# Segment softmax: the ScalarE schedule for exponentials and for turning the heads back into the attention buffer

A Trainium2 kernel in raw Bass, reviewed for correctness before it was run.

## The reference

~~~python
import numpy as np
import jax
import jax.numpy as jnp
def _softmax(x, axis=-1):
    return jax.nn.softmax(x, axis=axis)
def _gelu(x):
    return jax.nn.gelu(x, approximate=True)
def _silu(x):
    return jax.nn.silu(x)
def _sigmoid(x):
    return jax.nn.sigmoid(x)
def _layernorm(x, axis=-1, eps=1e-05):
    m = jnp.mean(x, axis=axis, keepdims=True)
    v = jnp.var(x, axis=axis, keepdims=True)
    return (x - m) / jnp.sqrt(v + eps)
def _scatter_add(tgt, idx, src, axis=0):
    return tgt.at[idx].add(src)
def _segment_sum(src, seg, n):
    return jax.ops.segment_sum(src, seg, n)
kernel_name = 'mk_gnn_resnorm_d2_gnn_r8_ada28f'
def setup_inputs(seed: int=0):
    np.random.seed(seed)
    _w = jnp.asarray
    def _rec_inputs():
        import jax
        import jax.numpy as jnp
        _gk = jax.random.key(seed)
        x = -0.0005121 + 1.001 * jax.random.normal(jax.random.fold_in(_gk, 1), (6250, 160), jnp.float32)
        _s = jax.random.randint(jax.random.fold_in(_gk, 2), (100000,), 0, 6250, jnp.int32)
        _d = jax.random.randint(jax.random.fold_in(_gk, 3), (100000,), 0, 6250, jnp.int32)
        _loop = jnp.arange(6250, dtype=jnp.int32)
        src = jnp.concatenate([_s, _d, _loop])
        dst = jnp.concatenate([_d, _s, _loop])
        _o = jnp.argsort(dst, stable=True)
        src = src[_o]
        dst = dst[_o]
        edge_attr_16 = jax.random.uniform(jax.random.fold_in(_gk, 12), (206250, 16), jnp.float32, 0.0, 1)
        edge_attr_4 = 0.000898722 + 1.00012 * jax.random.normal(jax.random.fold_in(_gk, 13), (206250, 4), jnp.float32)
        edge_attr_64 = 0.000152336 + 1.00009 * jax.random.normal(jax.random.fold_in(_gk, 14), (206250, 64), jnp.float32)
        return (x, src, dst, edge_attr_16, edge_attr_4, edge_attr_64)
    x, src, dst, edge_attr_16, edge_attr_4, edge_attr_64 = _rec_inputs()
    def _L0_gnn_setup():
        import jax, jax.numpy as jnp
        import numpy as np
        N, E = (2500, 40000)
        CS, CV = (64, 32)
        AS_, AV, H = (16, 8, 4)
        NB = 16
        SQRT3 = 1.7320508075688772
        SQRT2 = 1.4142135623730951
        EPS = 1e-05
        def _cg_tp(s, v, y0, y1, w_ss, w_sv, w_vs, w_vv0, w_vv1):
            out_s = jnp.concatenate([w_ss * s * y0[:, None], w_vv0 * (jnp.einsum('eci,ei->ec', v, y1) / SQRT3)], axis=-1)
            out_v = jnp.concatenate([(w_sv * s)[:, :, None] * y1[:, None, :], (w_vs * jnp.ones_like(v[..., 0]))[..., None] * v * y0[:, None, None], (w_vv1 * jnp.ones_like(v[..., 0]))[..., None] * (jnp.cross(v, y1[:, None, :]) / SQRT2)], axis=1)
            return (out_s, out_v)
        def _equiv_layernorm(s, v, gamma_s, beta_s, gamma_v):
            mu = jnp.mean(s, axis=-1, keepdims=True)
            var = jnp.var(s, axis=-1, keepdims=True)
            s_n = (s - mu) * jax.lax.rsqrt(var + EPS) * gamma_s + beta_s
            rms = jnp.sqrt(jnp.mean(jnp.sum(v * v, axis=-1), axis=-1, keepdims=True) + EPS)
            v_n = v / rms[..., None] * gamma_v[None, :, None]
            return (s_n, v_n)
        key = jax.random.key(seed)
        ks = jax.random.split(key, 26)
        def rn(k, shape, fan):
            return jax.random.normal(k, shape, jnp.float32) / np.sqrt(fan)
        D1S, D1V = (CS + CV, CS + 2 * CV)
        WN = 2 * CS + 3 * CV
        inp = {'node': jax.random.normal(ks[0], (N, CS + 3 * CV), jnp.float32), 'edge_index': jax.random.randint(ks[1], (2, E), 0, N, jnp.int64 if jax.config.jax_enable_x64 else jnp.int32), 'rbf': jax.random.uniform(ks[2], (E, NB), jnp.float32), 'rsh': jax.random.normal(ks[3], (E, 4), jnp.float32), 'gamma_s': jnp.ones((CS,), jnp.float32), 'beta_s': jnp.zeros((CS,), jnp.float32), 'gamma_v': jnp.ones((CV,), jnp.float32), 'Ws_src': rn(ks[4], (CS, CS), CS), 'Wv_src': rn(ks[5], (CV, CV), CV), 'Ws_dst': rn(ks[6], (CS, CS), CS), 'Wv_dst': rn(ks[7], (CV, CV), CV), 'W_rbf': rn(ks[8], (NB, WN), NB), 'W_alpha': rn(ks[9], (D1S, H * AS_), D1S), 'alpha_dot': rn(ks[10], (1, H, AS_), AS_), 'Ws_val': rn(ks[11], (D1S, CS), D1S), 'Wv_val': rn(ks[12], (D1V, CV), D1V), 'Wg': rn(ks[13], (CS, CV), CS), 'w2_ss': rn(ks[14], (CS,), 1), 'w2_sv': rn(ks[15], (CS,), 1), 'w2_vs': rn(ks[16], (CV,), 1), 'w2_vv0': rn(ks[17], (CV,), 1), 'w2_vv1': rn(ks[18], (CV,), 1), 'Ws_vlin': rn(ks[19], (D1S, H * AS_), D1S), 'Wv_vlin': rn(ks[20], (D1V, H * AV), D1V), 'Wps': rn(ks[21], (H * AS_, CS), H * AS_), 'Wpv': rn(ks[22], (H * AV, CV), H * AV)}
        return inp
    _L0_gnn_all = _L0_gnn_setup()
    _L0_gnn_in = {k: v for k, v in _L0_gnn_all.items() if k in ('gamma_s', 'beta_s', 'gamma_v', 'Ws_src', 'Wv_src', 'Ws_dst', 'Wv_dst', 'W_rbf', 'W_alpha', 'alpha_dot', 'Ws_val', 'Wv_val', 'Wg', 'w2_ss', 'w2_sv', 'w2_vs', 'w2_vv0', 'w2_vv1', 'Ws_vlin', 'Wv_vlin', 'Wps', 'Wpv')}
    del _L0_gnn_all
    def _L1_gnn_setup():
        import jax, jax.numpy as jnp
        import numpy as np
        N = 6250
        E = 62500
        MUL0 = 64
        MUL1 = 32
        DIM_KEY = 64
        WEIGHT_NUMEL = 64 + 64 + 32 + 32 + 32
        def _irreps_linear(s, v, w0, w1):
            so = s @ w0 * w0.shape[0] ** (-0.5)
            vo = jnp.einsum('nui,uv->nvi', v, w1) * w1.shape[0] ** (-0.5)
            return (so, vo)
        key = jax.random.key(seed)
        ks = jax.random.split(key, 12)
        x = jax.random.normal(ks[0], (N, MUL0 + 3 * MUL1), dtype=jnp.float32)
        edge_src = jax.random.randint(ks[1], (E,), 0, N, dtype=jnp.int32)
        edge_dst = jax.random.randint(ks[2], (E,), 0, N, dtype=jnp.int32)
        edge_query = jax.random.normal(ks[3], (E, DIM_KEY), dtype=jnp.float32)
        edge_sh = jax.random.normal(ks[4], (E, 4), dtype=jnp.float32)
        si_w0 = jax.random.normal(ks[5], (MUL0, MUL0), dtype=jnp.float32)
        si_w1 = jax.random.normal(ks[6], (MUL1, MUL1), dtype=jnp.float32)
        lin1_w0 = jax.random.normal(ks[7], (MUL0, MUL0), dtype=jnp.float32)
        lin1_w1 = jax.random.normal(ks[8], (MUL1, MUL1), dtype=jnp.float32)
        tp_weight = jax.random.normal(ks[9], (DIM_KEY, WEIGHT_NUMEL), dtype=jnp.float32)
        lin2_w0 = jax.random.normal(ks[10], (MUL0 + MUL1, MUL0), dtype=jnp.float32)
        lin2_w1 = jax.random.normal(ks[11], (MUL0 + MUL1, MUL1), dtype=jnp.float32)
        return {'x': x, 'edge_src': edge_src, 'edge_dst': edge_dst, 'edge_query': edge_query, 'edge_sh': edge_sh, 'si_w0': si_w0, 'si_w1': si_w1, 'lin1_w0': lin1_w0, 'lin1_w1': lin1_w1, 'tp_weight': tp_weight, 'lin2_w0': lin2_w0, 'lin2_w1': lin2_w1}
    _L1_gnn_all = _L1_gnn_setup()
    _L1_gnn_in = {k: v for k, v in _L1_gnn_all.items() if k in ('si_w0', 'si_w1', 'lin1_w0', 'lin1_w1', 'tp_weight', 'lin2_w0', 'lin2_w1')}
    del _L1_gnn_all
    return {'x': x, 'src': src, 'dst': dst, 'edge_attr_16': edge_attr_16, 'edge_attr_4': edge_attr_4, 'edge_attr_64': edge_attr_64, 'L0_gnn_gamma_s': _L0_gnn_in['gamma_s'], 'L0_gnn_beta_s': _L0_gnn_in['beta_s'], 'L0_gnn_gamma_v': _L0_gnn_in['gamma_v'], 'L0_gnn_Ws_src': _L0_gnn_in['Ws_src'], 'L0_gnn_Wv_src': _L0_gnn_in['Wv_src'], 'L0_gnn_Ws_dst': _L0_gnn_in['Ws_dst'], 'L0_gnn_Wv_dst': _L0_gnn_in['Wv_dst'], 'L0_gnn_W_rbf': _L0_gnn_in['W_rbf'], 'L0_gnn_W_alpha': _L0_gnn_in['W_alpha'], 'L0_gnn_alpha_dot': _L0_gnn_in['alpha_dot'], 'L0_gnn_Ws_val': _L0_gnn_in['Ws_val'], 'L0_gnn_Wv_val': _L0_gnn_in['Wv_val'], 'L0_gnn_Wg': _L0_gnn_in['Wg'], 'L0_gnn_w2_ss': _L0_gnn_in['w2_ss'], 'L0_gnn_w2_sv': _L0_gnn_in['w2_sv'], 'L0_gnn_w2_vs': _L0_gnn_in['w2_vs'], 'L0_gnn_w2_vv0': _L0_gnn_in['w2_vv0'], 'L0_gnn_w2_vv1': _L0_gnn_in['w2_vv1'], 'L0_gnn_Ws_vlin': _L0_gnn_in['Ws_vlin'], 'L0_gnn_Wv_vlin': _L0_gnn_in['Wv_vlin'], 'L0_gnn_Wps': _L0_gnn_in['Wps'], 'L0_gnn_Wpv': _L0_gnn_in['Wpv'], 'L1_gnn_si_w0': _L1_gnn_in['si_w0'], 'L1_gnn_si_w1': _L1_gnn_in['si_w1'], 'L1_gnn_lin1_w0': _L1_gnn_in['lin1_w0'], 'L1_gnn_lin1_w1': _L1_gnn_in['lin1_w1'], 'L1_gnn_tp_weight': _L1_gnn_in['tp_weight'], 'L1_gnn_lin2_w0': _L1_gnn_in['lin2_w0'], 'L1_gnn_lin2_w1': _L1_gnn_in['lin2_w1']}
def reference(x, src, dst, edge_attr_16, edge_attr_4, edge_attr_64, L0_gnn_gamma_s, L0_gnn_beta_s, L0_gnn_gamma_v, L0_gnn_Ws_src, L0_gnn_Wv_src, L0_gnn_Ws_dst, L0_gnn_Wv_dst, L0_gnn_W_rbf, L0_gnn_W_alpha, L0_gnn_alpha_dot, L0_gnn_Ws_val, L0_gnn_Wv_val, L0_gnn_Wg, L0_gnn_w2_ss, L0_gnn_w2_sv, L0_gnn_w2_vs, L0_gnn_w2_vv0, L0_gnn_w2_vv1, L0_gnn_Ws_vlin, L0_gnn_Wv_vlin, L0_gnn_Wps, L0_gnn_Wpv, L1_gnn_si_w0, L1_gnn_si_w1, L1_gnn_lin1_w0, L1_gnn_lin1_w1, L1_gnn_tp_weight, L1_gnn_lin2_w0, L1_gnn_lin2_w1):
    import jax
    import jax.numpy as jnp
    def _L0_gnn_ref(node, rbf, rsh, gamma_s, beta_s, gamma_v, Ws_src, Wv_src, Ws_dst, Wv_dst, W_rbf, W_alpha, alpha_dot, Ws_val, Wv_val, Wg, w2_ss, w2_sv, w2_vs, w2_vv0, w2_vv1, Ws_vlin, Wv_vlin, Wps, Wpv, edge_index):
        import jax, jax.numpy as jnp
        import numpy as np
        N, E = (2500, 40000)
        CS, CV = (64, 32)
        AS_, AV, H = (16, 8, 4)
        NB = 16
        SQRT3 = 1.7320508075688772
        SQRT2 = 1.4142135623730951
        EPS = 1e-05
        def _cg_tp(s, v, y0, y1, w_ss, w_sv, w_vs, w_vv0, w_vv1):
            out_s = jnp.concatenate([w_ss * s * y0[:, None], w_vv0 * (jnp.einsum('eci,ei->ec', v, y1) / SQRT3)], axis=-1)
            out_v = jnp.concatenate([(w_sv * s)[:, :, None] * y1[:, None, :], (w_vs * jnp.ones_like(v[..., 0]))[..., None] * v * y0[:, None, None], (w_vv1 * jnp.ones_like(v[..., 0]))[..., None] * (jnp.cross(v, y1[:, None, :]) / SQRT2)], axis=1)
            return (out_s, out_v)
        def _equiv_layernorm(s, v, gamma_s, beta_s, gamma_v):
            mu = jnp.mean(s, axis=-1, keepdims=True)
            var = jnp.var(s, axis=-1, keepdims=True)
            s_n = (s - mu) * jax.lax.rsqrt(var + EPS) * gamma_s + beta_s
            rms = jnp.sqrt(jnp.mean(jnp.sum(v * v, axis=-1), axis=-1, keepdims=True) + EPS)
            v_n = v / rms[..., None] * gamma_v[None, :, None]
            return (s_n, v_n)
        n = node.shape[0]
        e = rsh.shape[0]
        s = node[:, :CS]
        v = node[:, CS:].reshape(n, CV, 3)
        s_n, v_n = _equiv_layernorm(s, v, gamma_s, beta_s, gamma_v)
        src, dst = (edge_index[0], edge_index[1])
        msg_s = (s_n @ Ws_src)[src] + (s_n @ Ws_dst)[dst]
        msg_v = jnp.einsum('ncx,cd->ndx', v_n, Wv_src)[src] + jnp.einsum('ncx,cd->ndx', v_n, Wv_dst)[dst]
        y0, y1 = (rsh[:, 0], rsh[:, 1:4])
        w1 = rbf @ W_rbf
        m1_s, m1_v = _cg_tp(msg_s, msg_v, y0, y1, w1[:, :CS], w1[:, CS:2 * CS], w1[:, 2 * CS:2 * CS + CV], w1[:, 2 * CS + CV:2 * CS + 2 * CV], w1[:, 2 * CS + 2 * CV:])
        a = (m1_s @ W_alpha).reshape(e, H, AS_)
        a = jnp.where(a > 0, a, 0.2 * a)
        a = jnp.sum(a * alpha_dot, axis=-1, keepdims=True)
        amax = jax.ops.segment_max(a, dst, num_segments=n)
        amax = jnp.where(jnp.isfinite(amax), amax, 0.0)
        ex = jnp.exp(a - amax[dst])
        den = jax.ops.segment_sum(ex, dst, num_segments=n)
        alpha = ex / (den[dst] + 1e-16)
        val_s = m1_s @ Ws_val
        val_v = jnp.einsum('ecx,cd->edx', m1_v, Wv_val)
        val_v = val_v * jax.nn.sigmoid(val_s @ Wg)[..., None]
        val_s = jax.nn.sigmoid(val_s)
        m2_s, m2_v = _cg_tp(val_s, val_v, y0, y1, w2_ss, w2_sv, w2_vs, w2_vv0, w2_vv1)
        hs = (m2_s @ Ws_vlin).reshape(e, H, AS_)
        hv = jnp.einsum('ecx,cd->edx', m2_v, Wv_vlin).reshape(e, H, AV, 3)
        h = jnp.concatenate([hs, hv.reshape(e, H, AV * 3)], axis=-1)
        agg = jax.ops.segment_sum(alpha * h, dst, num_segments=n)
        agg_s = agg[:, :, :AS_].reshape(n, H * AS_)
        agg_v = agg[:, :, AS_:].reshape(n, H * AV, 3)
        out = node + jnp.concatenate([agg_s @ Wps, jnp.einsum('ncx,cd->ndx', agg_v, Wpv).reshape(n, CV * 3)], axis=-1)
        return out
    def _L1_gnn_ref(x, edge_src, edge_dst, edge_query, edge_sh, si_w0, si_w1, lin1_w0, lin1_w1, tp_weight, lin2_w0, lin2_w1):
        import jax, jax.numpy as jnp
        import numpy as np
        N = 6250
        E = 62500
        MUL0 = 64
        MUL1 = 32
        DIM_KEY = 64
        WEIGHT_NUMEL = 64 + 64 + 32 + 32 + 32
        def _irreps_linear(s, v, w0, w1):
            so = s @ w0 * w0.shape[0] ** (-0.5)
            vo = jnp.einsum('nui,uv->nvi', v, w1) * w1.shape[0] ** (-0.5)
            return (so, vo)
        n = x.shape[0]
        s_in = x[:, :MUL0]
        v_in = x[:, MUL0:].reshape(n, MUL1, 3)
        si_s, si_v = _irreps_linear(s_in, v_in, si_w0, si_w1)
        s_skip = jnp.concatenate([si_s, si_v.reshape(n, 3 * MUL1)], axis=1)
        h_s, h_v = _irreps_linear(s_in, v_in, lin1_w0, lin1_w1)
        es = h_s[edge_src]
        ev = h_v[edge_src]
        w = edge_query @ tp_weight
        w0, w1, w2a, w2b, w3 = (w[:, :64], w[:, 64:128], w[:, 128:160], w[:, 160:192], w[:, 192:224])
        sh_s = edge_sh[:, 0:1]
        sh_v = edge_sh[:, 1:4]
        out0 = w0 * es * sh_s
        out1 = (w1 * es)[:, :, None] * sh_v[:, None, :]
        out2 = 2.0 ** (-0.5) * (w2a * sh_s)[:, :, None] * ev + 0.5 * w2b[:, :, None] * jnp.cross(ev, sh_v[:, None, :])
        out3 = 3.0 ** (-0.5) * w3 * jnp.sum(ev * sh_v[:, None, :], axis=-1)
        edge_x = jnp.concatenate([out0, out1.reshape(-1, 3 * MUL0), out2.reshape(-1, 3 * MUL1), out3], axis=1)
        agg = jax.ops.segment_sum(edge_x, edge_dst, num_segments=n)
        a0 = agg[:, :64]
        a1 = agg[:, 64:256].reshape(n, 64, 3)
        a2 = agg[:, 256:352].reshape(n, 32, 3)
        a3 = agg[:, 352:384]
        scal = jnp.concatenate([a0, a3], axis=1) @ lin2_w0 * (MUL0 + MUL1) ** (-0.5)
        vec = jnp.einsum('nui,uv->nvi', jnp.concatenate([a1, a2], axis=1), lin2_w1) * (MUL0 + MUL1) ** (-0.5)
        conv_out = jnp.concatenate([scal, vec.reshape(n, 3 * MUL1)], axis=1)
        return s_skip + conv_out / 10.0
    edge_index = jnp.stack([src, dst])
    x = _layernorm(x + _L0_gnn_ref(x, edge_attr_16, edge_attr_4, L0_gnn_gamma_s, L0_gnn_beta_s, L0_gnn_gamma_v, L0_gnn_Ws_src, L0_gnn_Wv_src, L0_gnn_Ws_dst, L0_gnn_Wv_dst, L0_gnn_W_rbf, L0_gnn_W_alpha, L0_gnn_alpha_dot, L0_gnn_Ws_val, L0_gnn_Wv_val, L0_gnn_Wg, L0_gnn_w2_ss, L0_gnn_w2_sv, L0_gnn_w2_vs, L0_gnn_w2_vv0, L0_gnn_w2_vv1, L0_gnn_Ws_vlin, L0_gnn_Wv_vlin, L0_gnn_Wps, L0_gnn_Wpv, edge_index), axis=-1)
    x = _layernorm(x + _L1_gnn_ref(x, src, dst, edge_attr_64, edge_attr_4, L1_gnn_si_w0, L1_gnn_si_w1, L1_gnn_lin1_w0, L1_gnn_lin1_w1, L1_gnn_tp_weight, L1_gnn_lin2_w0, L1_gnn_lin2_w1), axis=-1)
    return x
_drawn_inputs = setup_inputs
def setup_inputs(seed=0):
    import zlib
    import numpy as np
    out = dict(_drawn_inputs(seed))
    spreads = {'L0_gnn_gamma_s': (1.0, 0.6), 'L0_gnn_beta_s': (0.0, 0.8), 'L0_gnn_gamma_v': (1.0, 0.6)}
    factors = {'L0_gnn_Wv_src': 2.714, 'L0_gnn_w2_vv1': 4.418}
    for name, (base, spread) in spreads.items():
        noise = np.random.default_rng([zlib.crc32(name.encode()), seed]).standard_normal(out[name].shape)
        drawn = base * np.exp(spread * noise) if base else spread * noise
        out[name] = jnp.asarray(drawn.astype(out[name].dtype))
    for name, factor in factors.items():
        out[name] = (out[name] * factor).astype(out[name].dtype)
    return out
~~~

## The kernel before

This version passed the check below.

Parts that the change does not touch are left out, as marked.

~~~python
from contextlib import ExitStack
import concourse.bass as bass
from concourse import mybir
import numpy as np
ALU = mybir.AluOpType
ACT = mybir.ActivationFunctionType
AX = mybir.AxisListType.X
F32 = mybir.dt.float32
I32 = mybir.dt.int32
P = 128
NODES = 6250
EDGES = 206250
CS, CV, H, AS, AV, NB = 64, 32, 4, 16, 8, 16
V3 = 3 * CV
C = CS + V3
BLOCKS = -(-NODES // P)
SUPER = -(-EDGES // 512) + (-(-EDGES // 512)) % 2
STEPS = SUPER + BLOCKS - 1
SCANG = -(-SUPER * 4 // P)
SCANT = SCANG * P
WY = 224
BIG = 1.5e38
FAR = 1 << 20
EPS = 1e-5
STEPS += STEPS % 2
LOADS = -(-STEPS // 8) * 8
PACK = [
# ... lines 28 to 36 left out
PLACE, PACKW = {}, 0
# ... lines 38 to 40 left out
FIRSTW = PLACE["iota"][1]
# ... lines 42 to 64 left out
def gnn(nc, io):
    tab_src = nc.dram_tensor("tab_src", [BLOCKS * P, C], F32).ap()
    tab_dst = nc.dram_tensor("tab_dst", [BLOCKS * P, C], F32).ap()
    tab_conv = nc.dram_tensor("tab_conv", [BLOCKS * P, C], F32).ap()
    h_dram = nc.dram_tensor("h_dram", [SUPER, P, 4 * C], F32).ap()
    with ExitStack() as top:
        pack = top.enter_context(nc.sbuf_tensor("pack_sb", [P, PACKW], F32))
        nodes = top.enter_context(nc.sbuf_tensor("nodes", [P, BLOCKS, C], F32))
        block128 = top.enter_context(nc.sbuf_tensor("block128", [P, STEPS], F32))
        step_s = top.enter_context(nc.sbuf_tensor("step_s", [P, LOADS], I32))
        step_b = top.enter_context(nc.sbuf_tensor("step_b", [P, STEPS], I32))
        yy = top.enter_context(nc.sbuf_tensor("yy", [P, 4 * SUPER], F32))
        psum = top.enter_context(nc.psum_tensor("psum", [P, 8, 512], F32))
# ... lines 78 to 85 left out
        with ExitStack() as mid:
            g["agg"] = mid.enter_context(nc.sbuf_tensor("agg0", [P, BLOCKS, C + H], F32))
            with ExitStack() as upper:
                g["alpha"] = upper.enter_context(nc.sbuf_tensor("alpha", [P, SCANT, H], F32))
                attention_edges(nc, g)
                g["dst_of"] = upper.enter_context(nc.sbuf_tensor("dst_of", [P, 4 * SUPER], I32))
                g["dst_in"] = upper.enter_context(nc.semaphore("dst_in"))
                segment_softmax(nc, g)
                attention_aggregate(nc, g)
            g["agg1"] = mid.enter_context(nc.sbuf_tensor("agg1", [P, BLOCKS, 384], F32))
# ... lines 96 to 99 left out
SEVENS = [(a, a + 7) for a in range(0, BLOCKS, 7)]
LATE0 = SEVENS[:-1] + [(42, 46), (46, 49)]
ARRIVALS = [(0, 3), (3, 7), (7, 21), (21, 49)]
def attention_input(nc, g):
# ... lines 104 to 108 left out
    with ExitStack() as ctx:
        def sb(name, shape, dt=F32):
            return ctx.enter_context(nc.sbuf_tensor(f"ai_{name}", shape, dt))
        def sem(name):
            return ctx.enter_context(nc.semaphore(f"ai_{name}"))
# ... lines 114 to 132 left out
        b_t, b_o = banks[0:2], banks[2:6]
        chunk_of = [c for c, (a, z) in enumerate(EARLY0) for _ in range(a, z)]
        rows = [t.rearrange("(b p) c -> p b c", p=P) for t in tables]
        with nc.Block() as block:
            @block.sync
            def _(sp):
# ... lines 139 to 141 left out
                sp.dma_start(yraw[:, :, :], io["yall"]).then_inc(y_in, 16)
                for c, (a, z) in enumerate(EARLY0):
                    cut = (a + z + 1) // 2
                    for lo, hi in ((a, cut), (cut, z)):
# ... lines 146 to 152 left out
            def _(act):
# ... lines 154 to 160 left out
                act.wait_ge(early, 32)
                for c, (a, z) in enumerate(EARLY0):
                    for b in range(a, z):
                        act.wait_ge(turned, b + 1)
# ... lines 165 to 180 left out
            def _(dve):
# ... lines 182 to 186 left out
                def norm(c, p):
# ... lines 188 to 194 left out
                    if p == 0:
                        for u, (lo, hi) in enumerate(ARRIVALS):
                            if lo <= a < hi:
                                dve.wait_ge(x_in[u], 16)
# ... lines 199 to 237 left out
                dve.tensor_scalar(g["step_b"][:, :], b_f[:, :], float(BLOCKS - 1), None, ALU.min)
                for c, (a, z) in enumerate(EARLY0):
                    n = z - a
                    for b in range(a, z):
# ... lines 242 to 305 left out
def attention_edges(nc, g):
    w, psum, banks, io = g["w"], g["psum"], g["banks"], g["io"]
    with ExitStack() as ctx:
        def sb(name, shape, dt=F32):
            return ctx.enter_context(nc.sbuf_tensor(f"ae_{name}", shape, dt))
        def sem(name):
            return ctx.enter_context(nc.semaphore(f"ae_{name}"))
# ... lines 313 to 359 left out
        with nc.Block() as block:
# ... lines 361 to 405 left out
            def _(dve):
# ... lines 407 to 412 left out
                def body(m):
                    t = m
                    if t.inside(SUPER):
# ... lines 416 to 420 left out
                        wait(dve, rest_done, t.n - 2)
                        for d, out in enumerate((diag[:, :, :, :], plus[:, :, :, :], minus)):
                            ins = dve.tensor_tensor(out, v, cyclic(ya, d), ALU.mult)
                        ins.then_inc(outer_done, 1)
# ... lines 425 to 466 left out
                    if t.inside(SUPER):
# ... lines 468 to 472 left out
                        dve.wait_ge(dot_done, last(t.n + 3, 1))
                        for d, out in enumerate((diag[:, :, 0:3, :], plus[:, :, :, :], minus)):
                            dve.tensor_tensor(out, here[:, :, 0:6:2, :], cyclic(yb, d), ALU.mult)
                        dve.wait_ge(yy_kept, t.n + 1)
# ... lines 477 to 549 left out
                    for i in range(2):
                        e = slice(P * (2 * half + i), P * (2 * half + i) + P)
                        pe.matmul(b_m[:, i, 0:200], first_t[0][:, e], w("m1_0"), start=True, stop=False)
                        pe.matmul(b_m[:, i, 200:296], first_t[1][:, e], w("m1_1"), start=False, stop=False)
                        ins = pe.matmul(b_m[:, i, 168:264], first_t[2][0:V3, e], w("m1_2"), start=False, stop=True)
                    ins.then_inc(pe_mapped, 1)
                def values_of(t, half):
                    wait(pe, values_kept, 2 * t.n + half)
                    for i in range(2):
                        e = slice(P * (2 * half + i), P * (2 * half + i) + P)
                        pe.matmul(b_h[:, i, 0:96], second_t[0][:, e], w("m2_0"), start=True, stop=False, skip_group_check=True)
                        pe.matmul(b_h[:, i, 96:192], second_t[1][:, e], w("m2_1"), start=False, stop=False, skip_group_check=True)
                        ins = pe.matmul(b_h[:, i, 32:P], second_t[2][:, e], w("m2_2"), start=False, stop=True, skip_group_check=True)
                    ins.then_inc(pe_values, 1)
                def body(m):
                    t = m + -1
                    if t.inside(SUPER):
                        pe.wait_ge(first_done, t.n + 1)
                        wait(pe, kept2, 3 * t.n - 7)
                        turn(t, 0)
                    t = m + -4
                    if t.inside(SUPER):
                        pe.wait_ge(kept2, 3 * t.n + 3)
                        values_of(t, 0)
                    t = m + -1
                    if t.inside(SUPER):
                        wait(pe, kept2, 3 * t.n - 6)
                        turn(t, 1)
                        pe.wait_ge(kept, 3 * t.n + 1)
                        turn(t, 2)
                    t = m + -4
                    if t.inside(SUPER):
                        values_of(t, 1)
                    t = m + -1
                    if t.inside(SUPER):
                        pe.wait_ge(kept, 3 * t.n + 3)
                        maps(t, 0)
                    t = m + -3
                    if t.inside(SUPER):
                        pe.wait_ge(bent_done, t.n + 1)
                        pe.wait_ge(scaled, t.n + 1)
                        pe.wait_ge(kept, last(3 * t.n + 8, 3))
                        turn2(t, 0)
                    t = m + 1
                    if t.inside(SUPER):
                        pe.wait_ge(spread, t.n + 1)
                        wait(pe, first_done, t.n)
                        for k in (0, 2, 1, 3):
                            q, half = slice(64 * (k // 2), 64 * (k // 2) + 64), WY * (k % 2)
                            ins = pe.matmul(b_w[:, k, :], rbfy[t.slot][q, :], w("wy")[q, half:half + WY], start=True, stop=True)
                        ins.then_inc(pe_weights, 1)
                    t = m + -3
                    if t.inside(SUPER):
                        pe.wait_ge(kept, last(3 * t.n + 9, 3))
                        turn2(t, 1)
                    t = m + -1
                    if t.inside(SUPER):
                        maps(t, 1)
                    t = m + -3
                    if t.inside(SUPER):
                        pe.wait_ge(kept2, 3 * t.n + 1)
                        turn2(t, 2)
                loop(pe, body, -1, SUPER + 4, SUPER, 4)
            @block.scalar
            def _(act):
                def keep_maps(t, half):
                    ks = slice(2 * half, 2 * half + 2)
                    act.wait_ge(pe_mapped, 2 * t.n + half + 1)
                    act.activation(mapped[t.slot][:, ks, 0:72], b_m[:, :, 0:72], ACT.Relu)
                    act.activation(gated[t.slot4][:, ks, 8:13:2, :], comps(b_m[:, :, 72:168]), ACT.Sigmoid)
                    act.activation(mapped[t.slot][:, ks, 72:200], b_m[:, :, 168:296], ACT.Copy).then_inc(mapped_kept, 1)
                def keep1(t, b):
                    rows = V3 if b == 2 else P
                    act.wait_ge(pe_turned, 3 * t.n + b + 1)
                    act.activation(first_t[b][0:rows, :], b_t[b % 2][0:rows, :], ACT.Copy).then_inc(kept, 1)
                def keep2(t, b):
                    act.wait_ge(pe_turned2, 3 * t.n + b + 1)
                    act.activation(second_t[b][:, :], b_t[(b + 1) % 2][:, :], ACT.Copy).then_inc(kept2, 1)
                def keep_values(t, half):
                    ks = slice(2 * half, 2 * half + 2)
                    act.wait_ge(pe_values, 2 * t.n + half + 1)
                    act.activation(values[t.slot][:, ks, :], b_h[:, :, 0:P], ACT.Copy)
                    act.activation(hout[t.slot4][:, ks, 0:CS], b_h[:, :, P:192], ACT.Copy).then_inc(values_kept, 1)
                def body(m):
                    t = m + -1
                    if t.inside(SUPER):
                        wait(act, pe_mapped, 2 * t.n)
                        keep1(t, 0)
                    t = m + -4
                    if t.inside(SUPER):
                        wait(act, values_done, t.n - 1)
                        wait(act, stored[t.slot4], 16 * t.quarter)
                        keep_values(t, 0)
                    t = m + -1
                    if t.inside(SUPER):
                        keep1(t, 1)
                        keep1(t, 2)
                    t = m + -4
                    if t.inside(SUPER):
                        keep_values(t, 1)
                    t = m + -1
                    if t.inside(SUPER):
                        wait(act, gate_done, t.n - 1)
                        wait(act, logit_done, t.n - 1)
                        wait(act, pe_turned2, 3 * t.n - 9)
                        keep_maps(t, 0)
                    t = m + -3
                    if t.inside(SUPER):
                        wait(act, pe_values, 2 * t.n)
                        keep2(t, 0)
                        act.wait_ge(logit_done, t.n + 1)
                        act.activation(g["alpha"][:, bass.ds(4 * t.n, 4), :].rearrange("p k h -> p (k h)"), logit[t.slot][:, :], ACT.Copy)\
                            .then_inc(logit_kept, 1)
                    t = m + -1
                    if t.inside(SUPER):
                        wait(act, outer2_done, t.n - 1)
                        act.activation(yy[t.slot][:, :], g["yy"][:, bass.ds(4 * t.n, 4)], ACT.Copy).then_inc(yy_kept, 1)
                    t = m + -3
                    if t.inside(SUPER):
                        keep2(t, 1)
                    t = m + -2
                    if t.inside(SUPER):
                        act.wait_ge(gate_done, t.n + 1)
                        act.wait_ge(late_in[t.slot4], 16 * (t.quarter + 1))
                        wait(act, pe_turned2, 3 * t.n - 3)
                        for k in range(4):
                            ins = act.activation(second[t.slot][:, k, 32:224].rearrange("p (b c) -> p b c", c=CV), gated[t.slot4][:, k, 0:12:2, :],
                                                 ACT.Identity, scale=y_late[t.slot4][:, k, 0:1])
                        ins.then_inc(scaled, 1)
                    t = m + -3
                    if t.inside(SUPER):
                        keep2(t, 2)
                    t = m + -1
                    if t.inside(SUPER):
                        keep_maps(t, 1)
                loop(act, body, 0, SUPER + 4, SUPER, 4)
def segment_softmax(nc, g):
    w, banks, io, alpha = g["w"], g["banks"], g["io"], g["alpha"]
    with ExitStack() as ctx:
        def sb(name, shape, dt=F32):
            return ctx.enter_context(nc.sbuf_tensor(f"sm_{name}", shape, dt))
        def sem(name):
            return ctx.enter_context(nc.semaphore(f"sm_{name}"))
        logit = sb("logit", [P, H, SCANT])
        forward = sb("forward", [P, H, SCANT])
        backward = alpha[:, :, :].rearrange("p t h -> p (t h)").rearrange("p (h t) -> p h t", h=H)
        dst = [sb(f"dst{i}", [P, SCANT], I32) for i in range(3)]
        gate = sb("gate", [P, 2, SCANT])
        whole4 = sb("whole4", [P, 2, H])
        reach = g["agg"][:, :, :].rearrange("p b c -> p (b c)")[:, 0:2 * SCANT].rearrange("p (d t) -> p d t", d=2)
        ends = sb("ends", [P, 2, H])
        rows = sb("rows", [H, 2, 2, P])
        carry = sb("carry", [H, 2, P + 2])
        first = sb("first", [P, 2, H])
        loaded, turned, kept, chain, ended, swapped, carried, returned, shifted, exped, back, back_kept = (
            sem(x) for x in ("loaded", "turned", "kept", "chain", "ended", "swapped", "carried", "returned",
                             "shifted", "exped", "back", "back_kept"))
        groups = [(h, j, min(4, SCANG - 4 * j)) for h in range(H) for j in range(-(-SCANG // 4))]
        by_group = alpha[:, :, :].rearrange("p (q g) h -> p h g q", g=SCANG)
        with nc.Block() as block:
            @block.sync
            def _(sp):
                for i in range(3):
                    sp.dma_start(dst[i][:, :], io["dst3"][i]).then_inc(loaded, 16)
                sp.dma_start(g["dst_of"][:, :], io["dst_of"]).then_inc(g["dst_in"], 16)
            @block.tensor
            def _(pe):
                for n, (h, j, cnt) in enumerate(groups):
                    wait(pe, kept, n - 3)
                    for i in range(cnt):
                        ins = pe.transpose(banks[n % 4][:, P * i:P * i + P], by_group[:, h, 4 * j + i, :], w("ident"))
                    ins.then_inc(turned, 1)
                for d in range(2):
                    pe.wait_ge(ended, d + 1)
                    pe.transpose(banks[4][0:H, 0:P], ends[:, d, :], w("ident"))
                    pe.transpose(banks[4][0:H, P:2 * P], whole4[:, d, :], w("ident")).then_inc(swapped, 1)
                    pe.wait_ge(carried, d + 1)
                    pe.transpose(banks[5][:, 0:H], carry[0:H, d, 2 * d:2 * d + P], w("ident")[0:H, 0:H]).then_inc(returned, 1)
                for n, (h, j, cnt) in enumerate(groups):
                    pe.wait_ge(exped, h + 1)
                    wait(pe, back_kept, n - 3)
                    for i in range(cnt):
                        at = P * (4 * j + i)
                        ins = pe.transpose(banks[n % 4][:, P * i:P * i + P], logit[:, h, at:at + P], w("ident"))
                    ins.then_inc(back, 1)
            @block.scalar
            def _(act):
                for n, (h, j, cnt) in enumerate(groups):
                    act.wait_ge(turned, n + 1)
                    act.activation(logit[:, h, 512 * j:512 * j + P * cnt], banks[n % 4][:, 0:P * cnt], ACT.Copy).then_inc(kept, 1)
                for h in range(H):
                    act.wait_ge(shifted, h + 1)
                    act.activation(logit[:, h, :], logit[:, h, :], ACT.Exp).then_inc(exped, 1)
                for n, (h, j, cnt) in enumerate(groups):
                    act.wait_ge(back, n + 1)
                    act.activation(by_group[:, h, 4 * j:4 * j + cnt, :],
                                   banks[n % 4][:, 0:P * cnt].rearrange("p (g q) -> p g q", q=P), ACT.Copy).then_inc(back_kept, 1)
            @block.vector
            def _(dve):
                links = [0]
                def link(ins):
                    links[0] += 1
                    ins.then_inc(chain, 1)
                    dve.wait_ge(chain, links[0])
                dve.memset(carry[:, :, :], -BIG)
                dve.wait_ge(loaded, 48)
                for d in range(2):
                    ins = dve.tensor_tensor(gate[:, d, :], dst[0][:, :], dst[1 + d][:, :], ALU.is_equal)
                link(ins)
                link(dve.tensor_scalar(gate[:, :, :], gate[:, :, :], 2 * BIG, -BIG, ALU.mult, ALU.add))
                def flip(x, d):
                    return x[:, ::-1] if d else x
                for d in range(2):
                    ins = dve.tensor_tensor_scan(flip(reach[:, d, :], d), flip(gate[:, d, :], d), flip(gate[:, d, :], d),
                                                 BIG, ALU.min, ALU.min)
                link(ins)
                for d, at in ((0, SCANT - 1), (1, 0)):
                    ins = dve.tensor_copy(whole4[:, d, :], reach[:, d, at:at + 1].to_broadcast([P, H]))
                link(ins)
                def scan(d, out, data, h):
                    return dve.tensor_tensor_scan(flip(out[:, h, :], d), flip(gate[:, d, :], d), flip(data[:, h, :], d),
                                                  -BIG, ALU.min, ALU.max)
                def carry_over(d):
                    dve.wait_ge(swapped, d + 1)
                    link(dve.tensor_copy(rows[:, d, :, :], banks[4][0:H, 0:2 * P].rearrange("p (a q) -> p a q", a=2)))
                    dve.tensor_tensor_scan(flip(carry[:, d, 1:P + 1], d), flip(rows[:, d, 1, :], d), flip(rows[:, d, 0, :], d),
                                           -BIG, ALU.min, ALU.max).then_inc(carried, 1)
                def take(d):
                    dve.wait_ge(returned, d + 1)
                    link(dve.tensor_copy(first[:, d, :], banks[5][:, 0:H]))
                def reached(d, h):
                    return dve.scalar_tensor_tensor(backward[:, h, :], reach[:, d, :], first[:, d, h:h + 1], backward[:, h, :],
                                                    ALU.min, ALU.max)
                dve.wait_ge(kept, len(groups))
                for h in range(H):
                    ins = scan(0, forward, logit, h)
                link(ins)
                dve.tensor_copy(ends[:, 0, :], forward[:, :, SCANT - 1]).then_inc(ended, 1)
                for h in range(H):
                    ins = scan(1, backward, forward, h)
                    if h == 0:
                        carry_over(0)
                    elif h == 1:
                        take(0)
                link(ins)
                dve.tensor_copy(ends[:, 1, :], backward[:, :, 0]).then_inc(ended, 1)
                dve.wait_ge(ended, 2)
                for h in range(H):
                    ins = reached(0, h)
                    if h == 0:
                        carry_over(1)
                    elif h == 1:
                        take(1)
                link(ins)
                for h in range(H + 1):
                    if h < H:
                        reached(1, h).then_inc(chain, 1)
                        links[0] += 1
                    if h:
                        dve.wait_ge(chain, links[0] - (1 if h < H else 0))
                        dve.tensor_tensor(logit[:, h - 1, :], logit[:, h - 1, :], backward[:, h - 1, :], ALU.subtract)\
                            .then_inc(shifted, 1)
def step_loads(sp, at, table, free, loads):
    s = sp.value_load(table[0:1, bass.ds(at.n, 1)], min_val=0, max_val=SUPER - 1)
    for sem, value in free:
        wait(sp, sem, value)
    for out, src, sem in loads:
        sp.dma_start(out, src[bass.ds(s, 1)].rearrange("a p c -> (a p) c")).then_inc(sem, 16)
def eight(nc, kind, table, at, most):
    _, values = nc.values_load_multi_w_load_instructions(table[0:1, bass.ds(at.n, 8)], engines=[kind], min_val=0, max_val=most)
    return values
def attention_aggregate(nc, g):
    w, banks, io, agg, dst_of = g["w"], g["banks"], g["io"], g["agg"], g["dst_of"]
    W = C + H
    ENG = mybir.EngineType
    with ExitStack() as ctx:
        def sb(name, shape, dt=F32):
            return ctx.enter_context(nc.sbuf_tensor(f"ag_{name}", shape, dt))
        def sem(name):
            return ctx.enter_context(nc.semaphore(f"ag_{name}"))
        val = [sb(f"val{u}", [P, 4, C]) for u in range(8)]
        exval = [sb(f"exval{u}", [P, 4, W]) for u in range(4)]
        wide = [sb(f"wide{u}", [P, 4, 3 * H]) for u in range(4)]
        hot = [sb(f"hot{u}", [P, 4, P]) for u in range(4)]
        ends = [sb(f"ends{u}", [P, 4]) for u in range(4)]
        loaded = [sem(f"loaded{u}") for u in range(8)]
        zeroed, hot_done, scalars_done, vectors_done, ex_done, summed, added = (sem(x) for x in (
            "zeroed", "hot_done", "scalars_done", "vectors_done", "ex_done", "summed", "added"))
        iota = banks[4][:, 0:P]
        shares = [banks[5 + u][:, 0:4 * H].rearrange("p (k h) -> p k h", k=4) for u in range(2)]
        with nc.Block() as block:
            @block.sync
            def _(sp):
                s = []
                def body(t):
                    if t.slot8 == 0:
                        s[:] = eight(nc, ENG.SP, g["step_s"], t, SUPER - 1)
                    wait(sp, scalars_done, t.n - 7)
                    wait(sp, vectors_done, t.n - 7)
                    sp.dma_start(val[t.slot8][:, :, :].rearrange("p k c -> p (k c)"),
                                 g["h_dram"][bass.ds(s[t.slot8], 1)].rearrange("a p c -> (a p) c")).then_inc(loaded[t.slot8], 16)
                loop(sp, body, 0, STEPS, STEPS)
            @block.gpsimd
            def _(pool):
                def body(t):
                    pool.wait_ge(loaded[t.slot8], 16 * (t.eighth + 1))
                    wait(pool, summed, t.n - 3)
                    pool.wait_ge(ex_done, t.n + 1)
                    pool.tensor_tensor(exval[t.slot4][:, :, CS:C].rearrange("p k (x c) -> p k x c", c=AV),
                                       val[t.slot8][:, :, CS:C].rearrange("p k (x c) -> p k x c", c=AV),
                                       wide[t.slot4][:, :, :].unsqueeze(3).to_broadcast([P, 4, 3 * H, AV]), ALU.mult)\
                        .then_inc(vectors_done, 1)
                loop(pool, body, 0, STEPS, STEPS)
            @block.scalar
            def _(act):
                act.wait_ge(g["dst_in"], 16)
                def body(t):
                    s = act.value_load(g["step_s"][0:1, bass.ds(t.n, 1)], min_val=0, max_val=SUPER - 1)
                    ex = g["alpha"][:, bass.ds(4 * s, 4), :]
                    wait(act, vectors_done, t.n - 3)
                    wait(act, scalars_done, t.n - 1)
                    wait(act, summed, t.n - 3)
                    act.activation(ends[t.slot4][:, :], dst_of[:, bass.ds(4 * s, 4)], ACT.Copy)
                    act.activation(shares[t.slot], ex, ACT.Copy)
                    act.activation(wide[t.slot4][:, :, :].rearrange("p k (x h) -> p k x h", h=H),
                                   ex.unsqueeze(2).to_broadcast([P, 4, 3, H]), ACT.Copy)
                    act.activation(exval[t.slot4][:, :, C:W], ex, ACT.Copy).then_inc(ex_done, 1)
                loop(act, body, 0, STEPS, STEPS)
            @block.vector
            def _(dve):
                dve.memset(agg[:, :, :], 0.0)
                dve.tensor_copy(iota, w("iota")).then_inc(zeroed, 1)
                dve.wait_ge(zeroed, 1)
                def body(m):
                    t = m
                    if t.inside(STEPS):
                        wait(dve, summed, t.n - 3)
                        dve.wait_ge(ex_done, t.n + 1)
                        dve.scalar_tensor_tensor(hot[t.slot4][:, :, :], iota.unsqueeze(1).to_broadcast([P, 4, P]),
                                                 g["block128"][:, bass.ds(t.n, 1)],
                                                 ends[t.slot4][:, :].unsqueeze(2).to_broadcast([P, 4, P]),
                                                 ALU.add, ALU.is_equal).then_inc(hot_done, 1)
                        dve.wait_ge(loaded[t.slot8], 16 * (t.eighth + 1))
                        dve.tensor_tensor(exval[t.slot4][:, :, 0:CS].rearrange("p k (h c) -> p k h c", h=H),
                                          val[t.slot8][:, :, 0:CS].rearrange("p k (h c) -> p k h c", h=H),
                                          shares[t.slot].unsqueeze(3).to_broadcast([P, 4, H, AS]), ALU.mult).then_inc(scalars_done, 1)
                    t = m + -2
                    if t.inside(STEPS):
                        b = dve.value_load(g["step_b"][0:1, bass.ds(t.n, 1)], min_val=0, max_val=BLOCKS - 1)
                        there = agg[:, bass.ds(b, 1), :].rearrange("p a c -> p (a c)")
                        dve.wait_ge(summed, t.n + 1)
                        wait(dve, added, t.n)
                        dve.tensor_tensor(there, there, banks[t.slot4][:, 0:W], ALU.add).then_inc(added, 1)
                loop(dve, body, 0, STEPS + 2, STEPS)
            @block.tensor
            def _(pe):
                def body(t):
                    pe.wait_ge(hot_done, t.n + 1)
                    pe.wait_ge(scalars_done, t.n + 1)
                    pe.wait_ge(vectors_done, t.n + 1)
                    pe.wait_ge(ex_done, t.n + 1)
                    wait(pe, added, t.n - 3)
                    for k in range(4):
                        ins = pe.matmul(banks[t.slot4][:, 0:W], hot[t.slot4][:, k, :], exval[t.slot4][:, k, :],
                                        start=(k == 0), stop=(k == 3))
                    ins.then_inc(summed, 1)
                loop(pe, body, 0, STEPS, STEPS)
def attention_output(nc, g):
    w, banks, agg, nodes = g["w"], g["banks"], g["agg"], g["nodes"]
    LAG = 14
    with ExitStack() as ctx:
        def sb(name, shape):
            return ctx.enter_context(nc.sbuf_tensor(f"ao_{name}", shape, F32))
        def sem(name):
            return ctx.enter_context(nc.semaphore(f"ao_{name}"))
        den, rden = sb("den", [P, BLOCKS, H]), sb("rden", [P, BLOCKS, H])
        square = sb("square", [P, 7, C])
        mean, mean1, var, var1, dev, inv = (sb(x, [P, 7]) for x in ("mean", "mean1", "var", "var1", "dev", "inv"))
        feat_u = [sb(f"feat_u{u}", [V3, 2, P]) for u in range(2)]
        feat_t = [sb(f"feat_t{u}", [V3, 2, P]) for u in range(2)]
        out = [sb(f"out{u}", [P, 7, C]) for u in range(2)]
        shared, u_turned, u_kept, u_mapped, updated, phase, rooted = (sem(x) for x in (
            "shared", "u_turned", "u_kept", "u_mapped", "updated", "phase", "rooted"))
        t_turned, t_kept, t_mapped, tabled, added, zeroed = (sem(x) for x in (
            "t_turned", "t_kept", "t_mapped", "tabled", "added", "zeroed"))
        stored = [sem("stored0"), sem("stored1")]
        bt_u, bo_u, bt_t, bo_t = banks[0:2], banks[2:4], banks[4:6], banks[6:8]
        rows = g["tab_conv"].rearrange("(b p) c -> p b c", p=P)
        with nc.Block() as block:
            @block.sync
            def _(sp):
                for c, (a, z) in enumerate(SEVENS):
                    for lo, hi in ((a, a + 4), (a + 4, z)):
                        sp.wait_ge(tabled, hi)
# ... lines 944 to 1050 left out
            def _(act):
                for m in range(BLOCKS + LAG + 1):
                    b = m
                    if b < BLOCKS:
                        act.wait_ge(u_turned, b + 1)
                        wait(act, u_mapped, b - 1)
                        act.activation(feat_u[b % 2][:, :, :].rearrange("p i q -> p (i q)"), bt_u[b % 2][0:V3, 0:2 * P], ACT.Copy)\
                            .then_inc(u_kept, 1)
                    b = m - LAG
                    if 0 <= b < BLOCKS:
                        act.wait_ge(t_turned, b + 1)
                        wait(act, t_mapped, b - 1)
                        act.activation(feat_t[b % 2][:, :, :].rearrange("p i q -> p (i q)"), bt_t[b % 2][0:V3, 0:2 * P], ACT.Copy)\
                            .then_inc(t_kept, 1)
                    b = m - LAG - 1
                    if 0 <= b < BLOCKS:
                        c = b // 7
                        act.wait_ge(t_mapped, b + 1)
                        if b % 7 == 0:
                            wait(act, stored[c % 2], 32 * (c // 2))
                        act.activation(out[c % 2][:, b % 7, :], bo_t[b % 2][:, 0:C], ACT.Copy).then_inc(tabled, 1)
                    c = (m - 10) // 7
                    if m % 7 == 3 and 0 <= c < len(SEVENS):
                        act.wait_ge(phase, 8 * c + 6)
                        act.activation(dev[:, :], var1[:, :], ACT.Sqrt).then_inc(rooted, 1)
def conv_edges(nc, g):
    w, psum, banks, io, agg = g["w"], g["psum"], g["banks"], g["io"], g["agg1"]
    WW = 224
    with ExitStack() as ctx:
        def sb(name, shape, dt=F32):
            return ctx.enter_context(nc.sbuf_tensor(f"ce_{name}", shape, dt))
        def sem(name):
            return ctx.enter_context(nc.semaphore(f"ce_{name}"))
# ... lines 1084 to 1227 left out
def conv_output(nc, g):
    w, banks, agg, nodes, io = g["w"], g["banks"], g["agg1"], g["nodes"], g["io"]
    with ExitStack() as ctx:
        def sb(name, shape):
            return ctx.enter_context(nc.sbuf_tensor(f"co_{name}", shape, F32))
        def sem(name):
            return ctx.enter_context(nc.semaphore(f"co_{name}"))
# ... lines 1235 to 1241 left out
        with nc.Block() as block:
            @block.sync
            def _(sp):
                for c, (a, z) in enumerate(LATE0):
                    sp.wait_ge(phase[c % 2], 8 * (c // 2) + 8)
                    sp.dma_start(io["out"][:, a:z, :], nodes[:, a:z, :]).then_inc(stored, 16)
                sp.wait_ge(stored, 16 * len(LATE0))
            @block.vector
            def _(dve):
# ... lines 1251 to 1276 left out
                for m in range(1, BLOCKS + 7):
                    b = m - 1
                    if b < BLOCKS:
                        dve.wait_ge(mapped, b + 1)
                        dve.tensor_tensor(nodes[:, b, :], nodes[:, b, :], b_o[b % 4][:, 0:C], ALU.add).then_inc(added, 1)
                    for c, (_, z) in enumerate(LATE0):
                        if m == z:
                            norm(c, 0)
# ... lines 1285 to 1313 left out
            def _(act):
                for m in range(BLOCKS + 6):
                    if m < BLOCKS:
                        act.wait_ge(turned, m + 1)
                        wait(act, mapped, m - 3)
                        act.activation(feat[m % 4][:, :, :].rearrange("p i q -> p (i q)"), b_t[m % 4][:, 0:3 * P], ACT.Copy)\
                            .then_inc(kept, 1)
                    for c, (_, z) in enumerate(LATE0):
                        if m == z + 4:
                            act.wait_ge(phase[c % 2], 8 * (c // 2) + 6)
# ... lines 1324 to 1326 left out
def lay_pack(i):
    W = {name: np.zeros((rows, cols), np.float32) for name, rows, cols in PACK}
# ... lines 1329 to 1358 left out
    W["r2_0"][:, 0] = np.concatenate([L0["w2_vv1"], np.tile(L0["w2_vs"], 3)])
# ... lines 1360 to 1384 left out
def lay_inputs(i):
    E = SUPER * 512
# ... lines 1387 to 1410 left out
def kernel(**inputs):
# ... lines 1412 to 1417 left out
    for name, a in lay_inputs(inputs).items():
        a = _np.ascontiguousarray(a)
        arrays[f"in_{name}"] = a
        io[name] = nc.dram_tensor(f"in_{name}", a.shape, _mybir.dt.from_np(a.dtype), kind="ExternalInput").ap()
    io["out"] = nc.dram_tensor("out_nodes", (P, BLOCKS, C), F32, kind="ExternalOutput").ap()
# ... lines 1423 to 1428 left out
~~~

## The change

The softmax over edges works head by head. VectorE subtracts the segment maximum, ScalarE takes the exponential, TensorE transposes the result back, and ScalarE copies it from PSUM into `alpha`. Previously ScalarE ran all four exponentials before any copy. The change groups the copies by head in `give_back` and issues head h-1's copies right after head h's exponential, so that TensorE transposes and ScalarE evacuation overlap VectorE's remaining subtractions.

~~~diff
--- before.py
+++ after.py
@@ -736,15 +736,21 @@
             def _(act):
                 for n, (h, j, cnt) in enumerate(groups):
                     act.wait_ge(turned, n + 1)
                     act.activation(logit[:, h, 512 * j:512 * j + P * cnt], banks[n % 4][:, 0:P * cnt], ACT.Copy).then_inc(kept, 1)
+                def give_back(h):
+                    for n, (of, j, cnt) in enumerate(groups):
+                        if of == h:
+                            act.wait_ge(back, n + 1)
+                            act.activation(by_group[:, h, 4 * j:4 * j + cnt, :],
+                                           banks[n % 4][:, 0:P * cnt].rearrange("p (g q) -> p g q", q=P), ACT.Copy)\
+                                .then_inc(back_kept, 1)
                 for h in range(H):
                     act.wait_ge(shifted, h + 1)
                     act.activation(logit[:, h, :], logit[:, h, :], ACT.Exp).then_inc(exped, 1)
-                for n, (h, j, cnt) in enumerate(groups):
-                    act.wait_ge(back, n + 1)
-                    act.activation(by_group[:, h, 4 * j:4 * j + cnt, :],
-                                   banks[n % 4][:, 0:P * cnt].rearrange("p (g q) -> p g q", q=P), ACT.Copy).then_inc(back_kept, 1)
+                    if h:
+                        give_back(h - 1)
+                give_back(H - 1)
             @block.vector
             def _(dve):
                 links = [0]
                 def link(ins):
~~~

## The check

The check is the build for the chip, then a run in the instruction-level simulator with its race detector on. The run must end, and the outputs must be finite and agree with the reference within bounds. The ways it can end:

A. it passes
B. a data race: two accesses to the same memory (SBUF, PSUM or DRAM) that nothing orders, a PSUM bank conflict among them
C. a semaphore race: a wait that different increments can meet, or an increment or clear that is not ordered with a wait and can change what the wait sees
D. deadlock or hang: instructions wait on each other for ever, whether the build finds the cycle, the simulator stops, or the run times out
E. NaN or inf turns up in an output or on the way
F. wrong values: finite, but they differ from the reference by more than the check allows
G. a read of memory that was never written or still holds another tile's data, or an access out of bounds
H. the build refuses the kernel: no space, an operand or instruction that the hardware rules do not allow, or a check of the builder such as low-precision accumulation
I. the chip stops the program with an error

## The review, before the run

**Sizes.** EDGES = 206250 gives SUPER = 404, so 1616 columns, SCANG = 13 and SCANT = 1664. Each head has four groups with counts 4, 4, 4, 1, and there are 16 groups in all.

**`alpha` under two views (highest risk).** Two views share the bytes of `alpha`:
- `backward` is `alpha` flattened and recut as `"p (h t) -> p h t"`. Head h owns flat elements 1664h to 1664h+1663.
- `by_group` is `"p (q g) h -> p h g q"`. Head h, column t = 13q + g lies at flat element 4t + h. One head therefore spreads over the whole buffer.

`give_back(0)` thus writes beyond head 0's part of `backward`. For j = 0 it writes 4(13q + g) for g in 0..3 and q in 0..127. For q = 64..95 these fall in 3328..4991, which is exactly `backward[:, 2, :]`. For q = 96..127 they fall in `backward[:, 3, :]`. That is 128 elements per partition in each, from the first copy alone.

VectorE still uses those heads. Its last loop issues `reached(1, h)`, which reads and writes `backward[:, h, :]`, and then the subtraction that reads `backward[:, h - 1, :]` and increments `shifted`.

When `shifted` reaches 2, `reached(1, 3)`, the subtraction of head 2 and the subtraction of head 3 are still to come.

**What orders the two.** ScalarE reaches `give_back(0)` after `act.wait_ge(shifted, h + 1)` with h = 1, so only `shifted >= 2` is known. Its other wait, `act.wait_ge(back, n + 1)`, follows transposes that wait on `exped >= 1` and therefore implies only head 0's subtraction. VectorE waits on nothing from ScalarE in this loop. Nothing orders the copies against the last three VectorE instructions.

The old code was safe because every copy came after the wait for `shifted >= 4`, when `backward` was dead. `give_back(1)`, at `shifted >= 3`, has the same gap against the subtraction of head 3. Only `give_back(2)` and `give_back(3)` start after `shifted >= 4`.

**Overlap in time.** By the rates in the Trainium skill's ScalarE and VectorE pages, an exponential over 1664 elements takes about 1.6 µs and each fp32 two-input VectorE pass about 1.9 µs.

From `shifted = 2`, `give_back(0)` starts near 1.6 µs. VectorE is then in `reached(1, 3)`, reads head 2 until about 3.8 µs and head 3 until about 5.7 µs. The overlap is real. The subtraction would use exponentials as maxima, and `reached(1, 3)` could overwrite returned values. Values would be wrong too, but the unordered access should be reported first.

**Semaphore counts.** `back` and `back_kept` still receive 16 increments each, in ascending n, because `groups` is ordered by head. Safe.

**Deadlock.** TensorE's groups 0..3 need only `exped >= 1`. Group 4 needs `back_kept >= 1`, which `give_back(0)` supplies after `exped` is already 2. Heads 2 and 3 repeat this pattern. No cycle.

**PSUM banks 0..3.** The forward copies finish before any exponential. On the way back, `wait(pe, back_kept, n - 3)` protects reuse and `back` orders the reads. Safe.

**`logit`.** The exponential of head h follows its subtraction, and the transposes follow `exped >= h + 1`. The heads are disjoint here. Safe.

**`reach`, `gate`, `first`, `carry`, banks 4 and 5.** Unchanged and untouched by the new order. Safe.

**Shapes, dtypes, uninitialised reads.** The activation operands are the same as before, and all of `logit` and `alpha` is treated as before. `by_group` always covered the whole buffer. Safe.

**Numerics.** The functions are unchanged. Disturbed maxima would be replaced by exponentials, so finite wrong values are likelier than inf.

**Least trusted place.** The call `give_back(h - 1)` inside the exponential loop, for h = 1 and h = 2, against VectorE's use of `backward`.

A 3%, B 92%, C 1%, D 1%, E 0.5%, F 2%, G 0.3%, H 0.1%, I 0.1%.

Forecast: B.

## The result

The version failed with a data race.

~~~text
RaceCondition: Single-core race (core 0)
WRITE(alpha) without proper synchronization with prior op READ(alpha) which is DVE instruction #11526, but this WRITE is only synchronized with DVE instructions through #11524.
Prior Instruction I-6316 : DVE TensorTensor wait:S[sm_chain]>=14 out=[dt.float32@sm_logit_set+3328:[[6656, 128], [1, 1664]]] in=[dt.float32@sm_logit_set+3328:[[6656, 128], [1, 1664]], dt.float32@alpha_set+3328:[[6656, 128], [1, 1664]]] op=AluOpType.subtract  update:S[sm_shifted]++1
Current Instruction I-6224 : ACT Activation wait:S[sm_back]>=1 out=[dt.float32@alpha_set:[[6656, 128], [4, 4], [52, 128]]] in=[dt.float32@psum_set:[[4096, 128], [1, 512]], 0, 1, 0] func=ActivationFunctionType.Copy  update:S[sm_back_kept]++1
~~~

## The repair

A later version passed the same check. Against the failing version:

~~~diff
--- before.py
+++ after.py
@@ -777,49 +777,49 @@
                                                   -BIG, ALU.min, ALU.max)
                 def carry_over(d):
                     dve.wait_ge(swapped, d + 1)
                     link(dve.tensor_copy(rows[:, d, :, :], banks[4][0:H, 0:2 * P].rearrange("p (a q) -> p a q", a=2)))
                     dve.tensor_tensor_scan(flip(carry[:, d, 1:P + 1], d), flip(rows[:, d, 1, :], d), flip(rows[:, d, 0, :], d),
                                            -BIG, ALU.min, ALU.max).then_inc(carried, 1)
                 def take(d):
                     dve.wait_ge(returned, d + 1)
                     link(dve.tensor_copy(first[:, d, :], banks[5][:, 0:H]))
-                def reached(d, h):
-                    return dve.scalar_tensor_tensor(backward[:, h, :], reach[:, d, :], first[:, d, h:h + 1], backward[:, h, :],
+                def reached(d, data, h):
+                    return dve.scalar_tensor_tensor(forward[:, h, :], reach[:, d, :], first[:, d, h:h + 1], data[:, h, :],
                                                     ALU.min, ALU.max)
                 dve.wait_ge(kept, len(groups))
                 for h in range(H):
                     ins = scan(0, forward, logit, h)
                 link(ins)
                 dve.tensor_copy(ends[:, 0, :], forward[:, :, SCANT - 1]).then_inc(ended, 1)
                 for h in range(H):
                     ins = scan(1, backward, forward, h)
                     if h == 0:
                         carry_over(0)
                     elif h == 1:
                         take(0)
                 link(ins)
                 dve.tensor_copy(ends[:, 1, :], backward[:, :, 0]).then_inc(ended, 1)
                 dve.wait_ge(ended, 2)
                 for h in range(H):
-                    ins = reached(0, h)
+                    ins = reached(0, backward, h)
                     if h == 0:
                         carry_over(1)
                     elif h == 1:
                         take(1)
                 link(ins)
                 for h in range(H + 1):
                     if h < H:
-                        reached(1, h).then_inc(chain, 1)
+                        reached(1, forward, h).then_inc(chain, 1)
                         links[0] += 1
                     if h:
                         dve.wait_ge(chain, links[0] - (1 if h < H else 0))
-                        dve.tensor_tensor(logit[:, h - 1, :], logit[:, h - 1, :], backward[:, h - 1, :], ALU.subtract)\
+                        dve.tensor_tensor(logit[:, h - 1, :], logit[:, h - 1, :], forward[:, h - 1, :], ALU.subtract)\
                             .then_inc(shifted, 1)
 def step_loads(sp, at, table, free, loads):
     s = sp.value_load(table[0:1, bass.ds(at.n, 1)], min_val=0, max_val=SUPER - 1)
     for sem, value in free:
         wait(sp, sem, value)
     for out, src, sem in loads:
         sp.dma_start(out, src[bass.ds(s, 1)].rearrange("a p c -> (a p) c")).then_inc(sem, 16)
 def eight(nc, kind, table, at, most):
     _, values = nc.values_load_multi_w_load_instructions(table[0:1, bass.ds(at.n, 8)], engines=[kind], min_val=0, max_val=most)
~~~

## Which parts matter

Each of these was run through the same check:

- only the part of the repair at lines 816 to 816 (from `dve.tensor_tensor(logit[:, h - 1, :], logit[:, h - 1, :], backward[:, `) of the failing version: failed with a data race ("RaceCondition: Single-core race (core 0) / WRITE(alpha) without proper synchronization with prior op WRITE(alpha) which is DVE instruction #11525, but this WRITE is only synchronized with DVE instructions through #11524. / Prior Instruction I-6314 : DVE TensorScalarPtr out=[dt.float32@alpha_set+4992:[[6656, 128], [1, 1664]]] in=[dt.float32@agg0_set+1664:[[8036, 128], [1, 1664]], dt.float32@sm_first_set+7:[[8, 128], [1, 1]], dt.float32@alpha_set+4992:[[6656, 128], [1, 1664]]] op0=AluOpType.min reverse0=False op1=AluOpType.max reverse1=False apply_transpos")
- the repair without its part at lines 816 to 816 (from `dve.tensor_tensor(logit[:, h - 1, :], logit[:, h - 1, :], backward[:, `) of the failing version: failed with a data race, as before

## Why

**Fault.** `alpha` holds two layouts at once. `backward` is `alpha` recut as `"p (h t) -> p h t"`, so head h is the contiguous elements 1664h to 1664h+1663. `by_group` spreads each head over the whole buffer with stride 4. `give_back(h - 1)` now runs inside the exponential loop, so nothing keeps ScalarE from writing through `by_group` while VectorE still works through `backward`.

**The order of VectorE's last loop.** It issues:
- `reached(1, 0)`, `reached(1, 1)`, subtraction 0
- `reached(1, 2)`, subtraction 1
- `reached(1, 3)`, subtraction 2, subtraction 3

Before this loop `links` has reached 11, so the four `reached(1, h)` bring `chain` to 12, 13, 14 and 15. Subtraction 2 waits for 15 - 1 = 14. The tool's prior instruction, `wait:S[sm_chain]>=14` reading `alpha_set+3328` (2 × 1664), is therefore subtraction 2, #11526. The run of line 816 alone names #11525, which writes `alpha_set+4992` (3 × 1664): this is `reached(1, 3)`. Counting back, #11524 is subtraction 1.

**The write.** Its pattern `alpha_set:[[6656, 128], [4, 4], [52, 128]]` with `wait:S[sm_back]>=1` is `give_back(0)`, group n = 0. Before it, ScalarE waited `act.wait_ge(shifted, h + 1)` with h = 1. That proves subtraction 1 and nothing later, which is the tool's "only synchronized with DVE instructions through #11524". The wait on `back` adds only head 0's chain. Columns q = 64..95 of the copy start at 52 × 64 = 3328 and end inside head 2; q = 96..127 lie in head 3. Before the change, every copy followed the wait for `shifted` = 4, after VectorE's last read of `backward`.

**Repair.** `reached` now writes `forward[:, h, :]`. Its input is `backward` for d = 0 and `forward` for d = 1, and the subtraction reads `forward`. VectorE's last access to `alpha` becomes the `reached(0, backward, h)` loop. That loop is closed by `link(ins)` before the first `reached(1, ...)`, hence before any `shifted`.

`forward` is free by then. Its last readers, the `scan(1, backward, forward, h)` calls, end at a `link` too, and ScalarE never touches it. This is a cure: the two engines no longer share the bytes at that time, and the early `give_back` stays as it was.

**Which parts count.** The runs show that both halves are needed.
- Line 816 alone moves subtraction 2's read off `alpha`, and the check then stops at the write of `reached(1, 3)`.
- Everything except line 816 leaves the subtraction reading `backward`, and it fails with a data race as before.

By the code, the signature and both calls belong together. If d = 1 kept `backward` as its input, it would still read head 3 of `alpha`; if d = 1 reads `forward`, d = 0 must write it. Those splits were not run. No line of the repair is unrelated.

**Not settled.** The check stopped at the first race, so the like gap of `give_back(1)` (at `shifted` = 3) against subtraction 3 was not reported. Whether the accesses overlapped in simulated time, and what values would have come out, is not shown. Another repair, keeping the buffers and waiting for `shifted` = 4 before the first `give_back`, would again put every copy after VectorE's last read of `backward`, and would give up the overlap of the copies with the subtractions; not run.

## On a chip

Yes, it could do harm on a chip: the Trainium skill's architecture page says that engines run in parallel and that unsynchronised access to the same memory is a real hazard. By the code, subtraction 2 or 3 could take returned exponentials for maxima, and `reached(1, 3)` could overwrite returned values. No chip run is shown, and how the timing would fall there is an estimate only.

## The review in hindsight

The review was right in letter, place and mechanism. The deciding step was to work out both views of `alpha` as flat elements: head h of `backward` at 1664h, `by_group` at 4(13q + g) + h. From this it found that q = 64..95 of the first copy falls in 3328..4991. The tool's two patterns show the same addresses.

It then asked what ScalarE's waits prove: "only `shifted >= 2` is known". It listed what VectorE still had to do, `reached(1, 3)` and the subtractions of heads 2 and 3. The tool named the first of those subtractions, and the part-run named `reached(1, 3)`. The subtraction of head 3 against `give_back(1)` was also claimed, and no printed message names it.

It left the order among the three conflicts open, which cost nothing. The claim that the overlap "is real" rests on estimated rates and was not tested by any run, but the forecast did not need it.

## What to carry to other kernels

When a change moves a producer or consumer earlier to gain overlap, list every view of the buffer it touches and compute flat addresses. Equal head indices under two rearrangements need not mean equal bytes. Then state what the waits now prove, by instruction, and look for accesses that only the old, later position had ordered. Where the buffer doubles as scratch, moving every late scratch access (writes, inputs and final reads together) to another dead buffer is one way to take the conflict away; check anew that waits order the other buffer's earlier accesses before its new ones. Here each of the two partial moves that were run still raced.
